# A change to a kernel

A Trainium2 kernel in raw Bass. Each change is traced through the code before it is run; then its result is given, and at the end why.

## The inputs

From the reference program:

~~~python
kernel_name = 'mk_cond_resid_d4_seqx_r4_f61d52'
~~~

The reference program's inputs, by name, type and shape:

~~~text
x: float32 [8, 256, 512]
cond_2048: float32 [8, 512]
L0_cond_Wq: float32 [256, 256]
L0_cond_Wk: float32 [256, 256]
L0_cond_Wv: float32 [256, 256]
L0_cond_b: float32 [1]
L1_cond_W_emb: float32 [512, 1024]
L1_cond_b_emb: float32 [1024]
L1_cond_g_norm: float32 [512]
L1_cond_W_qkv: float32 [512, 1536]
L1_cond_g_q: float32 [32]
L1_cond_g_k: float32 [32]
L1_cond_W_out: float32 [512, 512]
L2_cond_W_ih: float32 [512, 1536]
L2_cond_W_hh: float32 [512, 1536]
L2_cond_b_ih: float32 [1536]
L2_cond_b_hh: float32 [1536]
L3_cond_rms_weight: float32 [512]
L3_cond_Wk: float32 [512, 512]
L3_cond_Wo: float32 [512, 512]
L3_cond_ln_gamma: float32 [512]
L3_cond_ln_beta: float32 [512]
~~~

## The kernel

This version passes the check below. Parts that the changes do not touch are left out, as marked.

~~~python
# ... lines 1 to 4 stand in the diff
F16 = mybir.dt.float16
ALU = mybir.AluOpType
ACT = mybir.ActivationFunctionType
AX = mybir.AxisListType
P = 128
B, N, D = 8, 256, 512
H = 16
DH0 = N // H
DH1 = D // H
NC, DC = N // P, D // P
# ... lines 15 to 17 left out
TB = N // NB
EPS = 1e-6
QS = 32.0
LOGIT0 = 1.0 / (QS * QS * DH0 ** 0.5)
LOGIT1 = 1.0 / (QS * QS * DH1 ** 0.5)
ROW = 4096.0
# ... lines 24 to 28 left out
def build(nc, x, cond, Wq0, Wk0, Wv0, b0, W_emb, b_emb, g_norm, W_qkv, g_q, g_k, W_out,
          W_ih, W_hh, b_ih, b_hh, rms_w, Wk3, Wo3, gamma, beta, out):
    top = ExitStack()
    with top:
        def sem(name):
            return top.enter_context(nc.semaphore(name))
        def sb(ctx, name, shape, dt=F32):
            return ctx.enter_context(nc.sbuf_tensor(name, shape, dt))
        def scratch(name, shape, dt):
            return nc.dram_tensor(name, shape, dt, kind="Internal").ap()
# ... lines 39 to 41 left out
        pA, pB, pC, pD = [top.enter_context(nc.psum_tensor(f"bank_pair_{n}", [P, 2, 512], F32)) for n in "ABCD"]
        xT = sb(top, "xT", [P, DC, B, N])
        ident = sb(top, "ident", [P, P])
        condT = sb(top, "condT", [P, DC, B])
        rep = sb(top, "rep", [P, 2, H, D], F16)
        w_ih_ld = sem("w_ih_ld")
        attention(nc, sem, sb, x, cond, Wq0, Wk0, Wv0, b0, W_emb, b_emb, g_norm, W_qkv, g_q, g_k, W_out,
# ... lines 49 to 53 left out
        norm = (query_c, rms_c, beta_c, gamma_bc, sem("norm_ld"))
        norm_from = (cond, rms_w, beta, gamma)
        recurrence(nc, sem, sb, W_ih, W_hh, b_ih, b_hh, Wk3, Wo3, pA, pB, pC, pD, xT, ident, condT, rep, w_ih_ld, woT, block_sums,
                   norm, norm_from)
        block_attention(nc, sem, sb, out, pA, pB, pC, pD, xT, ident, key_weights(rep), woT, block_sums, norm)
# ... lines 59 to 63 left out
def attention(nc, sem, sb, x, cond, Wq0, Wk0, Wv0, b0, W_emb, b_emb, g_norm, W_qkv, g_q, g_k, W_out,
              mask_rows, parts0, parts1, pA, pB, pC, pD, xT, ident, condT, rep, W_ih, w_ih_ld):
    with ExitStack() as ctx:
        def t(name, shape, dt=F32):
            return sb(ctx, name, shape, dt)
        W0T = t("W0T", [P, 3, NC, N])
        wqkv = t("wqkv", [P, DC, 3 * D])
        wout = t("wout", [P, DC, D])
        film_scale = t("film_scale", [P, DC, B])
        film_shift = t("film_shift", [P, DC, B])
        head_ones = t("head_ones", [P, P])
        ones32 = t("ones32", [P, 32])
        row_const = t("row_const", [P, P], F16)
        gq = t("gq", [P, 1])
        gk = t("gk", [P, 1])
        xs = t("xs", [P, NC, D])
        mask_bc = t("mask_bc", [P, D])
        parts = t("parts", [P, 4, NC, D], F16)
# ... lines 82 to 86 left out
        q_rep = rep[:, 0, :, :]
        k_rep = rep[:, 1, :, :]
        v_aug = t("v_aug", [P, DC, H, 32])
        probs = [t(f"probs{n}", [P, 4, D]) for n in range(2)]
        head_max = t("head_max", [P, H * DC])
        max_row = t("max_row", [H * DC, P], F16)
# ... lines 93 to 102 left out
        hi1 = parts[:, 0:2, :, :].rearrange("p a c (e n) -> p a (c e) n", e=2)
        lo1 = parts[:, 2:4, :, :].rearrange("p a c (e n) -> p a (c e) n", e=2)
        q1_rep = t("q1_rep", [P, H, N], F16)
        k1_rep = t("k1_rep", [P, H, N], F16)
        max1_rows = t("max1_rows", [P, H, N], F16)
        v1 = t("v1", [P, NC, D])
        head_max1 = t("head_max1", [P, H * NC])
        max1_row = t("max1_row", [H * NC, P], F16)
        inv_sum = t("inv_sum", [P, N])
        tick = t("tick", [P, 1])
# ... lines 113 to 218 stand in the diff
                pe.wait_ge(c_w0, 48)
                for n in range(3):
                    for oc in range(NC):
                        for cc in range(NC):
                            last = nc.tensor.transpose((pA, pA, pB)[n][:, n % 2, cc * N + oc * P:cc * N + oc * P + P],
                                                       w0[n][:, oc, cc * P:cc * P + P], ident[:, :])
                last.then_inc(c_w0t, 1)
                pe.wait_ge(c_cond, 16)
# ... lines 227 to 242 stand in the diff
        s_ps, s_max, neg_max, max_ps, max_ok, st_ps, exp_ok, pv_ps, sums_ok, inv_ok, y_ok, x1_ok = (
            sem(n) for n in ("s_ps", "s_max", "neg_max", "max_ps", "max_ok", "st_ps", "exp_ok", "pv_ps", "sums_ok", "inv_ok", "y_ok", "x1_ok"))
        ss_ok, sse_ok, hln_ok, rstd_ok, xn_ok, xnT_ps, xnT_ok, qk_ps, sq_ok, hss_ps, hrs_ok, qn_ok, hi_ok, lo_ok, v1_ps, v1_ok = (
            sem(n) for n in ("ss_ok", "sse_ok", "hln_ok", "rstd_ok", "xn_ok", "xnT_ps", "xnT_ok", "qk_ps", "sq_ok", "hss_ps", "hrs_ok", "qn_ok",
                             "hi_ok", "lo_ok", "v1_ps", "v1_ok"))
        st_parts1, ld_rep1, s1_ps, s1_max, neg_max1, max1_ps, max1_ok, ld_max1, st1_ps, exp1_ok, pv1_ps, inv1_ok, log1_ok, oT_ok, res_ps, xT_ok = (
            sem(n) for n in ("st_parts1", "ld_rep1", "s1_ps", "s1_max", "neg_max1", "max1_ps", "max1_ok", "ld_max1", "st1_ps",
                             "exp1_ok", "pv1_ps", "inv1_ok", "log1_ok", "oT_ok", "res_ps", "xT_ok"))
        ticked, log0_ok, x1_last, ld_rep1_end = (sem(n) for n in ("ticked", "log0_ok", "x1_last", "ld_rep1_end"))
        block = ctx.enter_context(nc.Block())
        pair = [pA, pB]
        pair1 = [pC, pD]
        qk_bank = [pC[:, 0, :], pC[:, 1, :], pD[:, 1, :]]
# ... lines 256 to 258 left out
        def beside():
# ... lines 260 to 290 left out
            for u in free:
                yield "max", u
            yield "row", 0
            yield "out1", G - 1
        BESIDE = list(beside())
        ALONE0 = [("max", u) for u in range(U0)] + [("row", 0)]
        ALONE1 = [step for step in BESIDE if step[0] not in ("max", "row")]
        @block.sync
        def _(sp):
# ... lines 300 to 307 stand in the diff
                if not first:
                    sp.wait_ge(res_ps, b)
                sp.dma_start(x1[:, :, :], x[bass.ds(b, 1), :, :].rearrange("o (c p) d -> p (o c) d", p=P)).then_inc(ld_x1, 16)
            def spread(b, first=False):
                if not first:
                    sp.wait_ge(st_ps, b * U0)
                sp.dma_start(k_rep[64:67, :, :], mask_rows[bass.ds(b, 1), :, :].rearrange("o r t -> (o r) t").unsqueeze(1)
                             .broadcast_to([3, H, D])).then_inc(ld_rows, 16)
                for n, ready in enumerate((q_hi_ok, q_lo_ok, k_hi_ok, k_lo_ok)):
                    sp.wait_ge(ready, b + 1)
                    sp.dma_start(parts0[n].rearrange("(c h) d t -> (h d) c t", c=2), part[n][:, :, :]).then_inc(st_parts, 16)
                sp.wait_ge(st_parts, b * 64 + 64)
                for n, row in ((0, 0), (0, 32), (1, 16), (1, 48)):
                    sp.dma_start(q_rep[row:row + DH0, :, :], parts0[n].rearrange("h d t -> d h t")).then_inc(ld_rep, 16)
                for n, row in ((2, 0), (2, 16), (3, 32), (3, 48)):
                    sp.dma_start(k_rep[row:row + DH0, :, :], parts0[n].rearrange("h d t -> d h t")).then_inc(ld_rep, 16)
            def place_max(b):
                sp.wait_ge(max_ok, b + 1)
                sp.dma_start(q_rep[96:97, :, :].rearrange("o h (c t) -> o (h c) t", c=DC), max_row[:, :]).then_inc(ld_max, 16)
            def move_y(b):
                for g in range(G):
                    sp.wait_ge(y_ok, b * G + g + 1)
                    for j in range(4):
                        r = (4 * g + j) * DH0
                        sp.dma_start(y[r % P:r % P + DH0, r // P, :], y_pad[g % 2][32 * j:32 * j + DH0, :]).then_inc(ld_y[g % 2], 16)
            def spread1(e):
# ... lines 334 to 336 left out
                for n, chunks, rep1, rows, done in pieces:
                    c0, c1 = chunks[0], chunks[-1] + 1
                    sp.wait_ge(hi_ok, e * M8 + (n * DC + c1))
                    sp.wait_ge(lo_ok, e * M8 + (n * DC + c1))
                    for m, tile in enumerate((hi1, lo1)):
                        sp.dma_start(parts1[2 * n + m][4 * c0:4 * c1, :, :].rearrange("(c h) d t -> (h d) c t", h=4),
                                     tile[:, n, c0:c1, :]).then_inc(st_parts1, 16)
                    stored += 32
                    sp.wait_ge(st_parts1, e * 96 + stored)
                    for part1, row in rows:
                        sp.dma_start(rep1[row:row + DH1, 4 * c0:4 * c1, :], parts1[part1][4 * c0:4 * c1, :, :].rearrange("h d t -> d h t")).then_inc(done, 16)
# ... lines 348 to 355 stand in the diff
                move_y(e)
                spread(e + 1)
                spread1(e)
                place_max(e + 1)
                load_x1(e + 1)
            move_y(B - 1)
            sp.wait_ge(st_ps, B * U0)
            sp.dma_start(as_f32(rep)[:, 0:DC * 3 * D].rearrange("p (c n) -> p c n", c=DC),
                         W_ih.rearrange("(c p) n -> p c n", p=P)).then_inc(w_ih_ld, 16)
            spread1(B - 1)
        @block.tensor
        def _(pe):
            def project(b, first=False):
                pe.wait_ge(ld_x, b * 16 + 16)
                if not first:
                    pe.wait_ge(exp_ok, b * U0)
                for n, (bank, done) in enumerate(((pA, q_ps), (pB, k_ps))):
                    for oc in range(NC):
                        for c in range(NC):
                            last = nc.tensor.matmul(bank[:, oc, :], W0T[:, n, c, oc * P:oc * P + P], xs[:, c, :],
                                                    start=(c == 0), stop=(c == NC - 1))
                    last.then_inc(done, 1)
                if not first:
                    pe.wait_ge(y_ok, b * G)
                project_v(0)
            def project_v(half):
                for tc in range(2 * half, 2 * half + 2):
                    for c in range(NC):
                        last = nc.tensor.matmul(pC[:, tc // 2, (tc % 2) * N:(tc % 2) * N + N], xs[:, c, tc * P:tc * P + P],
                                                W0T[:, 2, c, :], start=(tc % 2 == 0 and c == 0), stop=(c == NC - 1),
                                                skip_group_check=True)
                if half == 1:
                    last.then_inc(v_ps, 1)
            def max_scores(b, u):
                if u == 0:
                    pe.wait_ge(ld_rep, b * 128 + 128)
                    pe.wait_ge(ld_rows, b * 16 + 16)
# ... lines 393 to 402 left out
            def max_to_row(b):
                pe.wait_ge(neg_max, b + 1)
                nc.tensor.matmul(pA[0:H * DC, 0, 0:P], head_max[:, :], ident[:, :], start=True, stop=True).then_inc(max_ps, 1)
            def attend(b, e=None):
# ... lines 407 to 409 left out
                pe.wait_ge(ld_max, b * 16 + 16)
# ... lines 411 to 452 left out
            def qk_chunk(e, m):
# ... lines 454 to 460 left out
                if m >= 1:
# ... lines 462 to 464 left out
                    nc.tensor.matmul(pD[:, 0, 0:N], head_ones[:, :], sq[(m - 1) % 2][:, :], start=True, stop=True).then_inc(hss_ps, 1)
# ... lines 466 to 475 left out
            def max1_scores(e, u):
# ... lines 477 to 485 left out
                for j in range(2):
                    for qc in range(NC):
                        last = nc.tensor.matmul(pair1[u % 2][:, j, qc * N:qc * N + N], q1_rep[:, 2 * u + j, qc * P:qc * P + P],
                                                k1_rep[:, 2 * u + j, :], start=(qc == 0), stop=(qc == NC - 1),
                                                skip_group_check=True)
                last.then_inc(s1_ps, 1)
            def max1_to_row(e):
                pe.wait_ge(neg_max1, e + 1)
                nc.tensor.matmul(pC[0:H * NC, 0, 0:P], head_max1[:, :], ident[:, :], start=True, stop=True).then_inc(max1_ps, 1)
            def scores1(e, h):
# ... lines 496 to 500 left out
                for kc in range(NC):
# ... lines 502 to 504 left out
                    last = nc.tensor.matmul(o, row_const[:, :], max1_rows[:, h, :], start=False, stop=True,
                                            skip_group_check=True)
                last.then_inc(st1_ps, 1)
            def weigh1(e, g):
# ... lines 509 to 511 left out
                for side in range(2):
                    for kc in range(NC):
                        for j in range(4):
                            h = 4 * g + j
                            v = ones32[:, :] if side else v1[:, kc, h * DH1:h * DH1 + DH1]
                            last = nc.tensor.matmul(pD[32 * j:32 * j + 32, g % 2, side * N:side * N + N], v,
                                                    probs[g % 2][:, j, kc * N:kc * N + N],
                                                    start=(side == 0 and kc == 0), stop=(kc == NC - 1), skip_group_check=True)
                last.then_inc(pv1_ps, 1)
            def residual(e, oc):
                if oc == 0:
                    pe.wait_ge(oT_ok, e * G + G)
                o = pD[:, oc // 2, (oc % 2) * N:(oc % 2) * N + N]
                for tc in range(NC):
                    nc.tensor.matmul(o[:, tc * P:tc * P + P], x1[:, tc, oc * P:oc * P + P], ident[:, :],
                                     start=(oc % 2 == 0 and tc == 0), stop=False, skip_group_check=True)
                for c in range(DC):
                    last = nc.tensor.matmul(o, wout[:, c, oc * P:oc * P + P], oT[:, c, :], start=False, stop=(c == DC - 1),
                                            skip_group_check=True)
                if oc == DC - 1:
                    last.then_inc(res_ps, 1)
            def steps(order, e, b):
                for kind, n in order:
                    if kind == "max":
                        max_scores(b, n)
                    elif kind == "row":
                        max_to_row(b)
                    elif kind == "qk":
                        qk_chunk(e, n)
                    elif kind == "v":
                        v_tokens(e, n)
                    elif kind == "max1":
                        max1_scores(e, n)
                    elif kind == "row1":
                        max1_to_row(e)
                    elif kind == "score1":
# ... lines 548 to 556 stand in the diff
                tokens(e)
                steps(BESIDE, e, e + 1)
                attend(e + 1, e)
            tokens(B - 1, last_one=True)
            steps(ALONE1, B - 1, None)
            for oc in range(DC):
                residual(B - 1, oc)
        @block.scalar
        def _(act):
            def q_parts(b):
                act.wait_ge(q_ps, b + 1)
                nc.scalar.activation(q_hi[:, :, :], pA[:, :, :], ACT.Copy, scale=QS).then_inc(q_hi_ok, 1)
            def kv_parts(b):
# ... lines 570 to 572 left out
                nc.scalar.activation(v_aug[:, :, :, 0:DH0], pC[:, :, :].rearrange("p a (b h d) -> p (a b) h d", b=2, d=DH0),
# ... lines 574 to 577 left out
            def attend(b):
                for u in range(U0):
# ... lines 580 to 582 left out
                    nc.scalar.activation(probs[u // 2 % 2][:, :, u % 2 * N:u % 2 * N + N],
# ... lines 584 to 599 left out
            def qk_chunk(e, m):
                def head_rms(m):
# ... lines 602 to 604 left out
                    nc.scalar.activation(head_rstd[m % 2][:, :], pD[:, 0, 0:N], ACT.Ln, bias=eps_h[:, 0:1]).then_inc(hln_ok, 1)
                    act.wait_ge(hln_ok, e * M8 + (m + 1))
                    nc.scalar.activation(head_rstd[m % 2][:, :], head_rstd[m % 2][:, :], ACT.Exp, scale=-0.5).then_inc(hrs_ok, 1)
                def hi_part(m):
                    if m == 0 and not isinstance(e, int):
                        act.wait_ge(st_parts, e * 64 + 128)
# ... lines 611 to 623 left out
            def inverse1(e, g):
# ... lines 625 to 627 left out
                nc.scalar.activation(inv_sum[:, :], pD[:, g % 2, N:2 * N], ACT.Ln).then_inc(log1_ok, 1)
                act.wait_ge(log1_ok, e * G + (g + 1))
                nc.scalar.activation(inv_sum[:, :], inv_sum[:, :], ACT.Exp, scale=-1.0).then_inc(inv1_ok, 1)
            def steps(order, e, b):
                for kind, n in order:
                    if kind == "row":
                        max_rows(b)
                    elif kind == "qk":
                        qk_chunk(e, n)
                    elif kind == "v" and n == NC * DC - 1:
                        act.wait_ge(v1_ps, e + 1)
                        nc.scalar.activation(v1[:, :, :], pD[:, :, :], ACT.Copy).then_inc(v1_ok, 1)
                    elif kind == "row1":
                        act.wait_ge(max1_ps, e + 1)
                        nc.scalar.activation(max1_row[:, :], pC[0:H * NC, 0, 0:P], ACT.Copy).then_inc(max1_ok, 1)
                    elif kind == "score1":
                        act.wait_ge(st1_ps, e * H + (n + 1))
                        if n == 0:
                            act.wait_ge(pv_ps, e * U0 + U0)
                        if n >= 8 and n % 4 == 0:
                            act.wait_ge(pv1_ps, e * G + (n // 4 - 1))
                        nc.scalar.activation(probs[(n // 4) % 2][:, n % 4, :], pC[:, n % 2, :], ACT.Exp, scale=LOGIT1).then_inc(exp1_ok, 1)
                    elif kind == "inv1":
                        inverse1(e, n)
# ... lines 652 to 664 left out
        def _(dve):
            def q_parts(b, first=False):
                dve.wait_ge(q_hi_ok, b + 1)
                nc.vector.scalar_tensor_tensor(out=q_lo[:, :, :], in0=pA[:, :, :], scalar=QS, in1=q_hi[:, :, :],
                                               op0=ALU.mult, op1=ALU.subtract).then_inc(q_lo_ok, 1)
                if not first:
                    add_last(b - 1)
                dve.wait_ge(ld_mask, b * 16 + 16)
# ... lines 673 to 677 left out
            def k_part(b):
                dve.wait_ge(kf_ok, b + 1)
                dve.wait_ge(k_hi_ok, b + 1)
                nc.vector.tensor_tensor(k_lo[:, :, :], kf[:, :, :], k_hi[:, :, :], ALU.subtract).then_inc(k_lo_ok, 1)
            def attend(b):
                for g in range(G):
# ... lines 684 to 687 left out
                    nc.vector.stream_shuffle(sums[:, :], pC[:, g % 2, :], [16 + n % 16 for n in range(32)]).then_inc(sums_ok, 1)
# ... lines 689 to 694 left out
                    nc.vector.tensor_tensor(y_pad[g % 2], pC[:, g % 2, :], sums[:, :], ALU.mult).then_inc(y_ok, 1)
            def add_last(e):
                for n in range(2):
                    dve.wait_ge(ld_y[n], e * 128 + 128)
                dve.wait_ge(ld_x1, e * 16 + 16)
                nc.vector.tensor_tensor(x1[:, NC - 1, :], x1[:, NC - 1, :], y[:, NC - 1, :], ALU.add).then_inc(x1_last, 1)
            def normalise(e):
                dve.wait_ge(rstd_ok, e + 1)
                for c in range(NC):
                    nc.vector.tensor_scalar(xn[:, c, :], x1[:, c, :], rstd[:, c:c + 1], D ** 0.5, ALU.mult, ALU.mult).then_inc(xn_ok, 1)
            def tokens(e):
                dve.wait_ge(xnT_ps, e + 1)
                for c in range(DC):
                    nc.vector.tensor_scalar(xnT[:, c, :], pD[:, c // 2, (c % 2) * N:(c % 2) * N + N],
                                            film_scale[:, c, bass.ds(e, 1)], film_shift[:, c, bass.ds(e, 1)],
                                            ALU.mult, ALU.add).then_inc(xnT_ok, 1)
            def qk_chunk(e, m):
                def lo_part(m):
                    dve.wait_ge(hi_ok, e * M8 + (m + 1))
                    nc.vector.tensor_tensor(lo1[:, m // DC, m % DC, :], qn[m % 2][:, :], hi1[:, m // DC, m % DC, :],
                                            ALU.subtract).then_inc(lo_ok, 1)
# ... lines 716 to 718 left out
                nc.vector.scalar_tensor_tensor(out=qn[m % 2][:, :], in0=qk_bank[m % 3][:, 0:N],
                                               scalar=(gq if m < DC else gk)[:, 0:1], in1=head_rstd[m % 2][:, :],
                                               op0=ALU.mult, op1=ALU.mult).then_inc(qn_ok, 1)
# ... lines 722 to 725 left out
            def steps(order, e, b):
                for kind, n in order:
                    if kind == "max":
                        dve.wait_ge(s_ps, b * U0 + (n + 1))
                        nc.vector.tensor_reduce(head_max[:, 2 * n:2 * n + 2], pair[n % 2][:, :, :], AX.X, ALU.max).then_inc(s_max, 1)
                    elif kind == "qk" and n >= 1:
                        qk_chunk(e, n - 1)
                    elif kind == "row":
                        dve.wait_ge(s_max, b * U0 + U0)
                        nc.vector.tensor_scalar(head_max[:, :], head_max[:, :], -1.0 / ROW, None, ALU.mult).then_inc(neg_max, 1)
                    elif kind == "max1":
                        dve.wait_ge(s1_ps, e * U1 + (n + 1))
                        nc.vector.tensor_reduce(head_max1[:, 4 * n:4 * n + 4], pair1[n % 2][:, :, :].rearrange("p j (q k) -> p (j q) k", q=NC),
                                                AX.X, ALU.max).then_inc(s1_max, 1)
                    elif kind == "row1":
                        dve.wait_ge(s1_max, e * U1 + U1)
                        nc.vector.tensor_scalar(head_max1[:, :], head_max1[:, :], -1.0 / ROW, None, ALU.mult).then_inc(neg_max1, 1)
                    elif kind == "out1":
                        dve.wait_ge(inv1_ok, e * G + (n + 1))
                        nc.vector.tensor_tensor(oT[:, n, :], pD[:, n % 2, 0:N], inv_sum[:, :], ALU.mult).then_inc(oT_ok, 1)
            def residual(e):
                dve.wait_ge(res_ps, e + 1)
# ... lines 748 to 756 stand in the diff
                normalise(e)
                k_part(e + 1)
                tokens(e)
                steps(BESIDE, e, e + 1)
                residual(e)
                attend(e + 1)
            add_last(B - 1)
            normalise(B - 1)
            tokens(B - 1)
            steps(ALONE1, B - 1, None)
# ... lines 767 to 772 stand in the diff
                    for n in range(2):
                        pool.wait_ge(ld_y[n], b * 128 + 64 * (c + 1))
                    nc.gpsimd.tensor_tensor(x1[:, c, :], x1[:, c, :], y[:, c, :], ALU.add).then_inc(x1_ok, 1)
def recurrence(nc, sem, sb, W_ih, W_hh, b_ih, b_hh, Wk3, Wo3, pA, pB, pC, pD, xT, ident, condT, rep, w_ld, woT, block_sums,
               norm, norm_from):
    with ExitStack() as ctx:
        def t(name, shape, dt=F32):
            return sb(ctx, name, shape, dt)
        w_in = [t(f"wih_{n}", [P, DC, 3 * D], F16) for n in ("hi", "lo")]
# ... lines 782 to 784 left out
        gi_rz = t("gi_rz", [P, N, 2 * DC, 2, B], F16)
        gi_n = t("gi_n", [P, N + 1, DC, B])
        x_part = t("x_part", [P, 2, DC, B, TB], F16)
        gi_f32 = t("gi_f32", [P, B, TB])
        spread16 = t("spread16", [P, P], F16)
        bias_in = t("bias_in", [P, MC])
        bias_hn = t("bias_hn", [P, DC, 2, B], F16)
        bias_f32 = t("bias_f32", [P, DC, B])
        state = [t(f"state{n}", [P, DC, B]) for n in range(2)]
        moving = t("moving", [P, DC, 2, B], F16)
# ... lines 795 to 812 left out
        w_ld2, b_ld, wi_hi, wi_lo, w_hi, w_lo, b_ok, h_ok, wko_ld, wT_ps, wT_ok, summed = (
            sem(n) for n in ("w_ld2", "b_ld", "wi_hi", "wi_lo", "w_hi", "w_lo", "b_ok", "h_ok", "wko_ld", "wT_ps", "wT_ok", "summed"))
        x_hi, x_lo, gi_ps, gi_out, gi_hi, gi_lo = (
            sem("gru_" + n) for n in ("x_hi", "x_lo", "gi_ps", "gi_out", "gi_hi", "gi_lo"))
        r_ps, n_ps, z_ps, r_sum, z_sum, r_ok, z_ok, n_mul, n_sum, n_ok, d_ok, zd_ok, hi_done, st_ok, lo_done = (
            sem("gru_" + n) for n in ("r_ps", "n_ps", "z_ps", "r_sum", "z_sum", "r_ok", "z_ok", "n_mul", "n_sum", "n_ok", "d_ok", "zd_ok", "hi_done", "st_ok",
                      "lo_done"))
        n_in, h_un, x_add, ticked = (sem("gru_" + n) for n in ("n_in", "h_un", "x_add", "ticked"))
# ... lines 821 to 852 left out
        def _(sp):
            sp.dma_start(bih_c[:, :], b_ih.rearrange("(c p) -> p c", p=P), allow_slow_non_contiguous=True).then_inc(b_ld, 16)
            sp.dma_start(bhh_c[:, :], b_hh.rearrange("(c p) -> p c", p=P), allow_slow_non_contiguous=True).then_inc(b_ld, 16)
# ... lines 856 to 859 left out
            cond, rms_w, beta, gamma = norm_from
            for tile, row in zip(columns, (cond[1:2, :].rearrange("a n -> (a n)"), rms_w, beta)):
                sp.dma_start(tile[:, :], row.rearrange("(c p) -> p c", p=P), allow_slow_non_contiguous=True).then_inc(norm_ld, 16)
            sp.dma_start(gamma_bc[:, :], gamma.rearrange("(a n) -> a n", a=1).broadcast_to([P, D])).then_inc(norm_ld, 16)
        @block.tensor
        def _(pe):
# ... lines 866 to 871 left out
            def step(step, j, blk, begins=False):
# ... lines 873 to 895 left out
                for part in range(2):
                    for ps, first, done in ((pR, 0, r_ps), (pN, 2 * DC, n_ps), (pZ, DC, z_ps)):
                        gate(ps, first, part, CHUNKS[1]).then_inc(done, 1)
# ... lines 899 to 932 left out
        def _(act):
# ... lines 934 to 942 left out
            def step(step, j, blk, begins=False):
                for kind, part in (("r", 0), ("z", 0), ("r", 1), ("n", 0), ("n", 1), ("z", 1)):
                    src, dst, ready, done = {"r": (r_pre, r_gate, r_sum, r_ok), "z": (z_pre, z_gate, z_sum, z_ok),
# ... lines 946 to 951 left out
            def evacuate(blk, m, bank, is_n, first=False):
                act.wait_ge(gi_ps, blk * MC + m + 1)
                src = bank.rearrange("p (b t) -> p b t", b=B)
                if is_n:
                    dst = gi_n[:, bass.ts(blk, TB), bass.ds(m - RZ, 1), :].rearrange("p t o b -> p b (t o)")
                    nc.scalar.activation(dst, src, ACT.Identity, bias=bias_in[:, bass.ds(m, 1)], scale=GS / WS).then_inc(gi_out, 1)
                else:
# ... lines 959 to 961 left out
                    nc.scalar.activation(dst, src, ACT.Identity, bias=bias_in[:, bass.ds(m, 1)], scale=IS / WS).then_inc(gi_hi, 1)
                    nc.scalar.activation(gi_f32[:, :, :], src, ACT.Identity, bias=bias_in[:, bass.ds(m, 1)], scale=IS / WS).then_inc(gi_out, 1)
# ... lines 964 to 970 left out
        def _(dve):
            dve.wait_ge(b_ld, 32)
            nc.vector.tensor_tensor(bias_in[:, 0:RZ], bih_c[:, 0:RZ], bhh_c[:, 0:RZ], ALU.add).then_inc(b_ok, 1)
            nc.vector.tensor_scalar(bias_in[:, RZ:], bih_c[:, RZ:], GS, None, ALU.mult).then_inc(b_ok, 1)
            nc.vector.tensor_scalar(bias_f32[:, :, :], bhh_c[:, RZ:].unsqueeze(2).broadcast_to([P, DC, B]), IS, None, ALU.mult).then_inc(b_ok, 1)
            nc.vector.tensor_scalar(spread16[:, :], ident[:, :], GS / IS, None, ALU.mult).then_inc(b_ok, 1)
            dve.wait_ge(b_ok, 3)
            nc.vector.tensor_scalar(bias_in[:, 0:RZ], bias_in[:, 0:RZ], IS, None, ALU.mult).then_inc(b_ok, 1)
            nc.vector.tensor_copy(bias_hn[:, :, 0, :], bias_f32[:, :, :]).then_inc(b_ok, 1)
            dve.wait_ge(b_ok, 6)
            nc.vector.tensor_tensor(bias_hn[:, :, 1, :], bias_f32[:, :, :], bias_hn[:, :, 0, :], ALU.subtract).then_inc(b_ok, 1)
            nc.vector.tensor_scalar(state[1][:, :, :], condT[:, :, :], HS, None, ALU.mult).then_inc(h_ok, 1)
            for part in range(2):
                nc.vector.tensor_scalar(moving[:, SLICE[part], 0, :], condT[:, SLICE[part], :], HS, None, ALU.mult).then_inc(hi_done, 1)
            dve.wait_ge(h_ok, 1)
            for part in range(2):
                dve.wait_ge(hi_done, part + 1)
                nc.vector.tensor_tensor(moving[:, SLICE[part], 1, :], state[1][:, SLICE[part], :], moving[:, SLICE[part], 0, :],
                                        ALU.subtract).then_inc(lo_done, 1)
            for n, (w, his, los) in enumerate(((w_in, wi_hi, wi_lo), (w_part, w_hi, w_lo))):
                for k in range(DC):
                    dve.wait_ge(his, k + 1)
                    nc.vector.scalar_tensor_tensor(out=w[1][:, k, :], in0=staged[n][:, k, :], scalar=WS, in1=w[0][:, k, :],
                                                   op0=ALU.mult, op1=ALU.subtract).then_inc(los, 1)
# ... lines 995 to 999 left out
            def step(step, j, blk, begins=False):
                old, new = state[1 - j % 2], state[j % 2]
                def sum_r(part):
                    dve.wait_ge(r_ps, step * 2 + (part + 1))
                    nc.vector.tensor_reduce(r_pre[:, SLICE[part], :], halves(pR[part]), AX.X, ALU.add).then_inc(r_sum, 1)
                def sum_z(part):
                    dve.wait_ge(z_ps, step * 2 + (part + 1))
                    nc.vector.tensor_reduce(z_pre[:, SLICE[part], :], halves(pZ[part]), AX.X, ALU.add).then_inc(z_sum, 1)
                def mul_n(part):
                    dve.wait_ge(n_ps, step * 2 + (part + 1))
                    dve.wait_ge(r_ok, step * 2 + (part + 1))
                    nc.vector.tensor_tensor(n_terms[:, SLICE[part], 0:2, :], pN[part].rearrange("p (c s b) -> p c s b", s=2, b=B),
                                            r_gate[:, SLICE[part], :].unsqueeze(2).broadcast_to([P, len(CHUNKS[part]), 2, B]),
                                            ALU.mult).then_inc(n_mul, 1)
                def sum_n(part):
# ... lines 1015 to 1017 left out
                    nc.vector.tensor_reduce(n_pre[:, SLICE[part], :], n_terms[:, SLICE[part], :, :].rearrange("p c s b -> p c b s"), AX.X,
                                            ALU.add).then_inc(n_sum, 1)
                def difference(part):
                    dve.wait_ge(n_ok, step * 2 + (part + 1))
                    nc.vector.scalar_tensor_tensor(out=diff[:, SLICE[part], :], in0=cand[:, SLICE[part], :], scalar=-HS,
                                                   in1=old[:, SLICE[part], :], op0=ALU.mult, op1=ALU.add).then_inc(d_ok, 1)
# ... lines 1024 to 1058 left out
        def _(pool):
            def split(blk, k):
                src = xT[:, bass.ds(k, 1), :, bass.ts(blk, TB)].rearrange("p o b t -> p (o b) t")
# ... lines 1062 to 1105 left out
        def t(name, shape, dt=F32):
            return sb(ctx, name, shape, dt)
# ... lines 1108 to 1320 left out
~~~

## The check

Each version is built for the chip and then run in the instruction-level simulator with its race detector on. The run must end, and the outputs must be finite and agree with the reference within bounds. A version can fail by a data race, a semaphore race, a deadlock, NaN or inf, wrong values, a read of memory that it has not written, or a refusal by the build. The simulator fills memory that was never written with NaN and refuses most reads of bytes that still belong to an earlier tile.

## Change 1, to the kernel above

~~~diff
--- before.py
+++ after.py
@@ -1,4 +1,5 @@
 from contextlib import ExitStack
+import numpy as np
 import concourse.bass as bass
 from concourse import mybir
 F32 = mybir.dt.float32
@@ -113,106 +114,69 @@
         eps_d = t("eps_d", [P, 1])
         eps_h = t("eps_h", [P, 1])
         oT = t("oT", [P, DC, N])
+        wemb = [p[:, :, :].rearrange("p a b -> p (a b)").rearrange("p (c n) -> p c n", c=2) for p in probs]
+        bemb_c = t("bemb_c", [P, 2 * DC])
+        gn_c = t("gn_c", [P, DC])
+        film = t("film", [P, 2 * DC, B])
+        bcol = t("bcol", [P, 1])
+        bcol16 = t("bcol16", [P, 1], F16)
+        low_sel = t("low_sel", [P, 1])
+        brow = t("brow", [P, 1])
+        c_cond, c_w0, c_emb, c_bias, c_vec, c_big, ld_x = (sem(n) for n in ("c_cond", "c_w0", "c_emb", "c_bias", "c_vec", "c_big", "ld_x"))
+        c_zero, c_fill, c_diag, c_rows, c_rows_out, c_gains = (sem(n) for n in ("c_zero", "c_fill", "c_diag", "c_rows", "c_rows_out", "c_gains"))
+        c_w0t, c_condt, c_copied, c_film, c_film_out, c_b, c_later = (
+            sem(n) for n in ("c_w0t", "c_condt", "c_copied", "c_film", "c_film_out", "c_b", "c_later"))
         with ExitStack() as prep:
             w0 = [w[:, :].rearrange("p (c n) -> p c n", c=NC) for w in (y_pad[0], y_pad[1], sums)]
             cond_sb = mask_bc[0:B, :]
             rows = y[0:B, :, :].rearrange("p a b -> p (a b)").bitcast(F16)[:, 0:3 * D].rearrange("p (r d) -> p r d", r=3)
-            wemb = [p[:, :, :] for p in probs]
-            bemb_c = sb(prep, "bemb_c", [P, 2 * DC])
-            gn_c = sb(prep, "gn_c", [P, DC])
-            bcol = sb(prep, "bcol", [P, 1])
-            bcol16 = sb(prep, "bcol16", [P, 1], F16)
-            low_sel = sb(prep, "low_sel", [P, 1])
-            brow = sb(prep, "brow", [P, 1])
-            film = sb(prep, "film", [P, 2 * DC, B])
-            c_cond, c_w0, c_emb, c_bias, c_vec, c_big = (sem(n) for n in ("c_cond", "c_w0", "c_emb", "c_bias", "c_vec", "c_big"))
-            c_zero, c_fill, c_diag, c_rows, c_rows_out, c_gains = (sem(n) for n in ("c_zero", "c_fill", "c_diag", "c_rows", "c_rows_out", "c_gains"))
-            c_w0t, c_w0t_out, c_condt, c_condt_out, c_film, c_film_out, c_b = (
-                sem(n) for n in ("c_w0t", "c_w0t_out", "c_condt", "c_condt_out", "c_film", "c_film_out", "c_b"))
             block = prep.enter_context(nc.Block())
             @block.sync
             def _(sp):
-                sp.dma_start(cond_sb, cond).then_inc(c_cond, 16)
                 for n, w in enumerate((Wq0, Wk0, Wv0)):
                     sp.dma_start(w0[n], w.rearrange("(c p) n -> p c n", p=P)).then_inc(c_w0, 16)
+                sp.dma_start(cond_sb, cond).then_inc(c_cond, 16)
+                sp.dma_start(xs[:, :, :], x[bass.ds(0, 1), :, :].rearrange("o (c p) d -> p (o c) d", p=P)).then_inc(ld_x, 16)
                 we = W_emb.rearrange("(c p) n -> p c n", p=P)
                 for n in range(2):
-                    sp.dma_start(wemb[n].rearrange("p a b -> p (a b)").rearrange("p (c n) -> p c n", c=2),
-                                 we[:, 2 * n:2 * n + 2, :]).then_inc(c_emb, 16)
-                sp.dma_start(wqkv[:, :, :], W_qkv.rearrange("(c p) n -> p c n", p=P)).then_inc(c_big, 16)
-                sp.dma_start(wout[:, :, :], W_out.rearrange("(c p) n -> p c n", p=P)).then_inc(c_big, 16)
+                    sp.dma_start(wemb[n], we[:, 2 * n:2 * n + 2, :]).then_inc(c_emb, 16)
                 sp.wait_ge(c_rows, 2)
                 sp.dma_start(mask_rows, rows[:, :, :]).then_inc(c_rows_out, 16)
-                sp.wait_ge(c_rows_out, 16)
-                sp.wait_ge(c_big, 32)
             @block.scalar
             def _(act):
                 nc.scalar.preload_act_table_set("natural_log_exp_and_others")
             @block.gpsimd
             def _(pool):
-                pool.dma_start(bcol[65:66, :], b0.rearrange("(a n) -> a n", a=1)).then_inc(c_bias, 16)
-                pool.dma_start(bcol[66:67, :], b0.rearrange("(a n) -> a n", a=1)).then_inc(c_bias, 16)
-                pool.dma_start(bemb_c[:, :], b_emb.rearrange("(c p) -> p c", p=P), allow_slow_non_contiguous=True).then_inc(c_vec, 16)
-                pool.dma_start(gn_c[:, :], g_norm.rearrange("(c p) -> p c", p=P), allow_slow_non_contiguous=True).then_inc(c_vec, 16)
-                for j in range(4):
-                    pool.dma_start(gq[32 * j:32 * j + 32, :], g_q.rearrange("(p a) -> p a", a=1)).then_inc(c_vec, 16)
-                    pool.dma_start(gk[32 * j:32 * j + 32, :], g_k.rearrange("(p a) -> p a", a=1)).then_inc(c_vec, 16)
-                pool.wait_ge(c_zero, 4)
+                pool.wait_ge(c_zero, 2)
                 pool.affine_select(out=ident[:, :], in_=ident[:, :], compare_op=ALU.not_equal, fill=1.0,
                                    base=0, pattern=[[-1, P]], channel_multiplier=1).then_inc(c_diag, 1)
                 pool.affine_select(out=low_sel[:, :], in_=low_sel[:, :], compare_op=ALU.not_equal, fill=1.0,
                                    base=-66, pattern=[[0, 1]], channel_multiplier=1).then_inc(c_diag, 1)
-                pool.wait_ge(c_vec, 160)
+                for row in (65, 66):
+                    pool.dma_start(bcol[row:row + 1, :], b0.rearrange("(a n) -> a n", a=1)).then_inc(c_bias, 16)
+                nc.gpsimd.memset(k_rep[:, :, :].bitcast(F32), 0.0).then_inc(c_fill, 1)
             @block.vector
             def _(dve):
-                for tile in (ident, head_ones, row_const, low_sel):
+                for tile in (ident, low_sel, head_ones, row_const):
                     nc.vector.memset(tile[:, :], 0.0).then_inc(c_zero, 1)
-                nc.vector.memset(q_rep[:, :, :].bitcast(F32), 0.0).then_inc(c_b, 1)
-                nc.vector.memset(k_rep[:, :, :].bitcast(F32), 0.0).then_inc(c_b, 1)
-                nc.vector.memset(max1_rows[:, :, :].bitcast(F32), 0.0).then_inc(c_fill, 1)
                 nc.vector.memset(ones32[:, :], 1.0).then_inc(c_fill, 1)
                 nc.vector.memset(eps_d[:, :], D * EPS).then_inc(c_fill, 1)
                 nc.vector.memset(eps_h[:, :], DH1 * EPS).then_inc(c_fill, 1)
-                nc.vector.memset(v_aug[:, :, :, :], 1.0).then_inc(c_fill, 1)
+                nc.vector.memset(bcol[64:65, :], ROW).then_inc(c_fill, 1)
                 dve.wait_ge(c_zero, 4)
                 nc.vector.memset(row_const[0:1, :], ROW).then_inc(c_fill, 1)
                 for j in range(4):
                     nc.vector.memset(head_ones[32 * j:32 * j + 32, 32 * j:32 * j + 32], 1.0).then_inc(c_fill, 1)
+                nc.vector.memset(q_rep[:, :, :].bitcast(F32), 0.0).then_inc(c_fill, 1)
                 dve.wait_ge(c_cond, 16)
                 nc.vector.tensor_scalar(rows[:, 0, :], cond_sb[:, :], MASKED, -MASKED, ALU.mult, ALU.add).then_inc(c_rows, 1)
                 nc.vector.tensor_copy(rows[:, 1:3, :], cond_sb[:, :].unsqueeze(1).broadcast_to([B, 2, D])).then_inc(c_rows, 1)
-                dve.wait_ge(c_vec, 160)
-                nc.vector.tensor_scalar(gq[:, :], gq[:, :], QS * DH1 ** 0.5, None, ALU.mult).then_inc(c_gains, 1)
-                nc.vector.tensor_scalar(gk[:, :], gk[:, :], QS * DH1 ** 0.5, None, ALU.mult).then_inc(c_gains, 1)
-                dve.wait_ge(c_b, 2)
-                nc.vector.memset(k_rep[96:97, :, :], ROW).then_inc(c_b, 1)
-                nc.vector.memset(bcol[64:65, :], ROW).then_inc(c_b, 1)
-                dve.wait_ge(c_bias, 32)
-                dve.wait_ge(c_b, 4)
-                dve.wait_ge(c_diag, 2)
-                nc.vector.tensor_copy(bcol16[64:67, :], bcol[64:67, :]).then_inc(c_b, 1)
-                dve.wait_ge(c_b, 5)
-                nc.vector.tensor_tensor(brow[64:67, :], bcol16[64:67, :], low_sel[64:67, :], ALU.mult).then_inc(c_b, 1)
-                dve.wait_ge(c_b, 6)
-                nc.vector.tensor_tensor(brow[64:67, :], bcol[64:67, :], brow[64:67, :], ALU.subtract).then_inc(c_b, 1)
-                dve.wait_ge(c_b, 7)
-                nc.vector.tensor_scalar(q_rep[64:67, :, :], q_rep[64:67, :, :], brow[64:67, 0:1], None, ALU.add).then_inc(c_b, 1)
                 dve.wait_ge(c_w0t, 1)
                 for n in range(3):
                     src = (pA, pA, pB)[n][:, n % 2, :].rearrange("p (c o) -> p c o", c=NC)
-                    last = nc.vector.tensor_copy(W0T[:, n, :, :], src)
-                last.then_inc(c_w0t_out, 1)
+                    nc.vector.tensor_copy(W0T[:, n, :, :], src).then_inc(c_copied, 1)
                 dve.wait_ge(c_condt, 1)
-                nc.vector.tensor_copy(condT[:, :, :], pC[:, 0, 0:DC * B].rearrange("p (c b) -> p c b", c=DC)).then_inc(c_condt_out, 1)
-                dve.wait_ge(c_film, 1)
-                nc.vector.tensor_tensor(film[:, :, :], pD[:, 0, 0:2 * DC * B].rearrange("p (c b) -> p c b", c=2 * DC),
-                                        bemb_c[:, :].unsqueeze(2).broadcast_to([P, 2 * DC, B]), ALU.add).then_inc(c_film_out, 1)
-                dve.wait_ge(c_film_out, 1)
-                nc.vector.tensor_scalar(film_scale[:, :, :], film[:, 0:DC, :], 1.0, None, ALU.add).then_inc(c_film_out, 1)
-                nc.vector.tensor_copy(film_shift[:, :, :], film[:, DC:, :]).then_inc(c_film_out, 1)
-                dve.wait_ge(c_film_out, 3)
-                nc.vector.tensor_tensor(film_scale[:, :, :], film_scale[:, :, :],
-                                        gn_c[:, :].unsqueeze(2).broadcast_to([P, DC, B]), ALU.mult).then_inc(c_film_out, 1)
+                nc.vector.tensor_copy(condT[:, :, :], pC[:, 0, 0:DC * B].rearrange("p (c b) -> p c b", c=DC)).then_inc(c_copied, 1)
             @block.tensor
             def _(pe):
                 pe.wait_ge(c_diag, 1)
@@ -227,16 +191,8 @@
                 for c in range(DC):
                     last = nc.tensor.transpose(pC[:, 0, c * B:c * B + B], cond_sb[:, c * P:c * P + P], ident[0:B, 0:B])
                 last.then_inc(c_condt, 1)
-                pe.wait_ge(c_condt_out, 1)
-                pe.wait_ge(c_emb, 32)
-                for m in range(2 * DC):
-                    for k in range(DC):
-                        w = wemb[k // 2].rearrange("p a b -> p (a b)").rearrange("p (c n) -> p c n", c=2)
-                        last = nc.tensor.matmul(pD[:, 0, m * B:m * B + B], w[:, k % 2, m * P:m * P + P], condT[:, k, :],
-                                                start=(m == 0 and k == 0), stop=(k == DC - 1), skip_group_check=True)
-                last.then_inc(c_film, 1)
-        ld_x, ld_x1, ld_mask, ld_rows, st_parts, ld_rep, ld_max = (
-            sem(n) for n in ("ld_x", "ld_x1", "ld_mask", "ld_rows", "st_parts", "ld_rep", "ld_max"))
+        ld_x1, ld_mask, ld_rows, st_parts, ld_rep, ld_max = (
+            sem(n) for n in ("ld_x1", "ld_mask", "ld_rows", "st_parts", "ld_rep", "ld_max"))
         ld_y = [sem(f"ld_y{n}") for n in range(2)]
         q_ps, k_ps, v_ps, q_hi_ok, q_lo_ok, kf_ok, k_hi_ok, k_lo_ok, v_ok = (
             sem(n) for n in ("q_ps", "k_ps", "v_ps", "q_hi_ok", "q_lo_ok", "kf_ok", "k_hi_ok", "k_lo_ok", "v_ok"))
@@ -300,8 +256,7 @@
             def load_x(b, first=False):
                 if not first:
                     sp.wait_ge(v_ps, b)
-                sp.dma_start(xs[:, :, :], x[bass.ds(b, 1), :, :].rearrange("o (c p) d -> p (o c) d", p=P)).then_inc(ld_x, 16)
-                if not first:
+                    sp.dma_start(xs[:, :, :], x[bass.ds(b, 1), :, :].rearrange("o (c p) d -> p (o c) d", p=P)).then_inc(ld_x, 16)
                     sp.wait_ge(kf_ok, b)
                 sp.dma_start(mask_bc[:, :], cond[bass.ds(b, 1), :].broadcast_to([P, D])).then_inc(ld_mask, 16)
             def load_x1(b, first=False):
@@ -348,8 +303,11 @@
                 sp.wait_ge(max1_ok, e + 1)
                 sp.dma_start(max1_rows[0:1, :, :].rearrange("o h (c t) -> o (h c) t", c=NC), max1_row[:, :]).then_inc(ld_max1, 16)
             load_x(0, first=True)
+            sp.wait_ge(c_rows_out, 16)
+            spread(0, first=True)
             load_x1(0, first=True)
-            spread(0, first=True)
+            sp.dma_start(wqkv[:, :, :], W_qkv.rearrange("(c p) n -> p c n", p=P)).then_inc(c_big, 16)
+            sp.dma_start(wout[:, :, :], W_out.rearrange("(c p) n -> p c n", p=P)).then_inc(c_big, 16)
             place_max(0)
             with sp.Fori(0, B - 1) as e:
                 load_x(e + 1)
@@ -548,9 +506,23 @@
                         scores1(e, n)
                     elif kind == "weigh1":
                         weigh1(e, n)
+            def film_chunk(m):
+                for k in range(DC):
+                    last = nc.tensor.matmul(pD[:, 0, m * B:m * B + B], wemb[k // 2][:, k % 2, m * P:m * P + P], condT[:, k, :],
+                                            start=(m == 0 and k == 0), stop=(k == DC - 1), skip_group_check=True)
+                last.then_inc(c_film, 1)
             project(0, first=True)
             project_v(1)
-            steps(ALONE0, None, 0)
+            pe.wait_ge(c_emb, 32)
+            for m in range(DC):
+                film_chunk(m)
+            pe.wait_ge(c_b, 4)
+            for n, (kind, u) in enumerate(ALONE0):
+                steps([(kind, u)], None, 0)
+                if n % DC == DC - 1 and n < DC * DC:
+                    film_chunk(DC + n // DC)
+            pe.wait_ge(c_later, 3)
+            pe.wait_ge(c_big, 32)
             attend(0)
             with pe.Fori(0, B - 1) as e:
                 project(e + 1)
@@ -748,9 +720,29 @@
                 dve.wait_ge(oT_ok, e * G + G)
                 nc.vector.tensor_tensor(xT[:, :, bass.ds(e, 1), :].rearrange("p c o t -> p c (o t)"),
                                         pD[:, :, :].rearrange("p a (b t) -> p (a b) t", b=2), oT[:, :, :], ALU.add).then_inc(xT_ok, 1)
+            dve.wait_ge(c_bias, 32)
+            nc.vector.tensor_copy(bcol16[64:67, :], bcol[64:67, :]).then_inc(c_b, 1)
+            dve.wait_ge(c_b, 1)
+            nc.vector.tensor_tensor(brow[64:67, :], bcol16[64:67, :], low_sel[64:67, :], ALU.mult).then_inc(c_b, 1)
+            dve.wait_ge(c_b, 2)
+            nc.vector.tensor_tensor(brow[64:67, :], bcol[64:67, :], brow[64:67, :], ALU.subtract).then_inc(c_b, 1)
+            dve.wait_ge(c_b, 3)
+            nc.vector.tensor_scalar(q_rep[64:67, :, :], q_rep[64:67, :, :], brow[64:67, 0:1], None, ALU.add).then_inc(c_b, 1)
             q_parts(0, first=True)
             k_part(0)
             steps(ALONE0, None, 0)
+            dve.wait_ge(c_vec, 160)
+            dve.wait_ge(c_film, 2 * DC)
+            nc.vector.tensor_tensor(film[:, :, :], pD[:, 0, 0:2 * DC * B].rearrange("p (c b) -> p c b", c=2 * DC),
+                                    bemb_c[:, :].unsqueeze(2).broadcast_to([P, 2 * DC, B]), ALU.add).then_inc(c_film_out, 1)
+            dve.wait_ge(c_film_out, 1)
+            nc.vector.tensor_scalar(film_scale[:, :, :], film[:, 0:DC, :], 1.0, None, ALU.add).then_inc(c_film_out, 1)
+            nc.vector.tensor_copy(film_shift[:, :, :], film[:, DC:, :]).then_inc(c_film_out, 1)
+            dve.wait_ge(c_film_out, 3)
+            nc.vector.tensor_tensor(film_scale[:, :, :], film_scale[:, :, :],
+                                    gn_c[:, :].unsqueeze(2).broadcast_to([P, DC, B]), ALU.mult).then_inc(c_film_out, 1)
+            nc.vector.tensor_scalar(gq[:, :], gq[:, :], QS * DH1 ** 0.5, None, ALU.mult).then_inc(c_gains, 1)
+            nc.vector.tensor_scalar(gk[:, :], gk[:, :], QS * DH1 ** 0.5, None, ALU.mult).then_inc(c_gains, 1)
             attend(0)
             with dve.Fori(0, B - 1) as e:
                 q_parts(e + 1)
@@ -767,6 +759,15 @@
             residual(B - 1)
         @block.gpsimd
         def _(pool):
+            pair_of_rows = float(np.array([ROW, ROW], np.float16).view(np.float32)[0])
+            nc.gpsimd.memset(v_aug[:, :, :, DH0:], 1.0).then_inc(c_later, 1)
+            for tile, v in ((bemb_c, b_emb), (gn_c, g_norm)):
+                pool.dma_start(tile[:, :], v.rearrange("(c p) -> p c", p=P), allow_slow_non_contiguous=True).then_inc(c_vec, 16)
+            nc.gpsimd.memset(k_rep[96:97, :, :].bitcast(F32), pair_of_rows).then_inc(c_later, 1)
+            nc.gpsimd.memset(max1_rows[:, :, :].bitcast(F32), 0.0).then_inc(c_later, 1)
+            for j in range(4):
+                for tile, v in ((gq, g_q), (gk, g_k)):
+                    pool.dma_start(tile[32 * j:32 * j + 32, :], v.rearrange("(p a) -> p a", a=1)).then_inc(c_vec, 16)
             with pool.Fori(0, B) as b:
                 pool.wait_ge(ld_x1, b * 16 + 16)
                 for c in range(NC - 1):
~~~

### Trace

1. Hunks in order.
- H1: imports numpy.
- H2: `wemb` (alias of `probs`), `bemb_c`, `gn_c`, `film`, `bcol`, `bcol16`, `low_sel`, `brow` move from `prep` to `ctx`. New semaphores are `c_copied` and `c_later`; `ld_x` is declared earlier. SP adds the `xs` load and loses `wqkv`, `wout` and the waits `c_rows_out`, `c_big`. Pool loses the vector DMAs and `c_vec` wait, waits `c_zero` 2 and gains the `k_rep` memset. DVE loses the bias rows, film, gains and the memsets of `v_aug`, `max1_rows`, `k_rep`.
- H3: the film matmuls (pD bank 0) leave prep PE.
- H4: `load_x(first)` loads only `mask_bc`.
- H5: SP order becomes `c_rows_out` wait, `spread(0)`, `load_x1(0)`, `wqkv`, `wout`, `place_max(0)`.
- H6: PE `film_chunk`, interleaved with `ALONE0`; waits `c_emb`, `c_b`, `c_later`, `c_big`.
- H7: main DVE gets the bias rows, film and gains.
- H8: main Pool gets three memsets (`c_later`) and ten DMAs (`c_vec`).

2. Block boundary. The passing code has main PE read `W0T` with no wait on `c_w0t_out`, and its prep SP ends with `sp.wait_ge(c_rows_out, 16)` and `c_big` 32. These lines are consistent with a boundary that orders engine instructions but not DMAs still in flight. The Trainium skill does not say what the boundary does. DMAs that now cross it, each with its waiter:
- `xs`: `pe.wait_ge(ld_x, b * 16 + 16)`.
- `wemb`: `pe.wait_ge(c_emb, 32)`.
- `mask_rows`: `sp.wait_ge(c_rows_out, 16)` ahead of `spread(0)`.
- `bcol`: `dve.wait_ge(c_bias, 32)`.
All four have a wait on the full count before their first reader.

3. Prep, within the block. The memset order is `ident, low_sel, head_ones, row_const`, so `c_zero` 2 covers the two tiles that Pool's `affine_select` touches. The Trainium skill, page "PSUM — Partial Sum Buffer", gives the VectorE queue as strict FIFO and engine-attached increments as firing on completion. `bcol[64:65]` (DVE) and rows 65, 66 (DMA) are disjoint partitions. Pool's `k_rep` memset and DVE's `q_rep` memset are the two halves of `rep`. `c_fill` has no printed waiter, so mixed increments meet no wait. `cond_sb` is `mask_bc[0:B]`; its readers are engine instructions of prep, behind `c_cond` 16, and the `mask_bc` load comes in the next block.

4. `ld_x` counts. The prep load gives 16 for b=0. `load_x(1)` waits `v_ps` 1, gives 32, and `project(1)` waits 32; b=7 waits 128. `v_ps` 1 follows PE's wait on 16, so only one load is in flight at a time.

5. The `mask_rows` store reads `rows`, an alias of `y[0:B]`. `y` is next written by `move_y(0)`, issued by SP after `c_rows_out` 16. Ordered.

6. `load_x1(0)` now follows `spread(0)`. `spread(0)` waits on `q_hi_ok`, `q_lo_ok`, `k_hi_ok`, `k_lo_ok`. `q_parts(0, first=True)` skips `add_last`, so none of these needs `ld_x1`. DVE's new head waits `c_bias`, issued in prep. No cycle. `place_max(0)` waits `max_ok` 1, from `max_to_row(0)`, which PE issues before `c_later` and `c_big`; both big loads are issued before that SP wait.

7. Film on PE. H=16 and `head_max[:, 2n:2n+2]` over 64 columns give U0=32, so `ALONE0` has 33 entries. Chunks 0 to 3 run first; n=3, 7, 11, 15 give chunks 4, 5, 6, 7; n=19 fails `n < 16`. `c_film` ends at 8, equal to `2 * DC`. Only m=0, k=0 starts; chunks use columns 8m to 8m+8 of pD bank 0. Does another start clear those bits? `max` uses `pair` = pA, pB, `max_to_row` uses pA, `project_v` uses pC. Lines 393 to 402 are left out; DVE's reduce reads `pair[n % 2]`, which fixes the banks. pD is untouched.

8. `wemb` aliases `probs`. ACT's `attend(0)` writes `probs` after scores from PE's `attend(0)`, which waits `ld_max` 16 ← `max_ok` ← `max_ps` on `max_to_row`, a matmul issued after chunk 7. The Trainium skill, page "TensorE: Matmul & The Clock Gate", states that matmuls complete in program order. The reads are finished.

9. DVE's film read of pD bank 0 waits `c_film` 8. The next PE write to pD could be in `attend(0)` or `tokens(0)`; those lines are left out. `attend(0)` without `e` shows pC as its output (`sums`, `y_pad` read pC). `normalise(0)` on DVE comes after the film read, and `xn_ok` feeds the pD transposes that `xnT_ps` reports. `film_scale` is read in DVE `tokens(0)` and `gq`, `gk` in `qk_chunk`, each behind later DVE ops and waits such as `q_hi_ok`, `xnT_ps`, which depend on DVE's `y_ok` and `xn_ok`, incremented after those writes.

10. `c_vec`: 2 + 8 DMAs, 160, waited at the full count by DVE only. `c_b`: fresh count 1 to 4 on DVE, each read-after-write behind its wait; PE waits 4 before any `max` step reads `q_rep[64:67]`. In `spread` and `place_max` SP writes `q_rep` rows 0 to 63 and 96, disjoint from these.

11. `v_aug`. Pool writes `[..., DH0:]`, columns 16 to 31; ACT writes `0:DH0`. Disjoint bytes, together the whole tile. PE reads it in `attend(0)`, after `c_later` 3. `max1_rows` is read in `scores1`, later, and its row 0 DMA waits `max1_ok`, downstream of that wait.

12. `k_rep[96:97]`. Previously written in prep; now written by Pool in the main block, and `pe.wait_ge(c_later, 3)` stands after the `ALONE0` loop. Do the `max` matmuls read partition 96 of `k_rep`? The operand slices are in lines 393 to 402, left out. The printed evidence: steady-state `place_max(e + 1)` writes `q_rep[96]` after `max_ok`, and during the `max` steps for b+1 that row holds the maximum of b. A contraction including row 96 would add ROW times that stale value to the scores, so the passing code fits a max pass over fewer rows, although a full-width read is not excluded by a printed line. If it is full width, the Pool memset and PE's read are unordered: `q_ps`, `ld_rep`, `c_b` carry no Pool increment, and `c_vec` reaches DVE only after `ALONE0`. The constant is two F16 4096 values, 0x6C006C00, a finite normal float32; the slice is 8192 F16, 4096 words, start partition 96.

13. Space. The moved tiles total about 8×4 + 4×4 + 256 + 14 bytes per partition and had room during prep alongside the earlier `ctx` tiles; growth is small.

14. Weighing. Counts agree, every crossing DMA has its wait, and no cycle appears. No printed line shows a fault. The riskiest new access is Pool's write of `k_rep[96:97]`, closed for `attend(0)` by `pe.wait_ge(c_later, 3)` and for the `max` steps only by the unseen slice; a data race there is the leading alternative, followed by pD in step 9. The forecast is a pass.

Verdict before the run: it passes the check (chance of passing: 62 in 100).

### Result

The version failed with a data race.

~~~text
RaceCondition: Serialization hazard (Pool instruction with Q7 core 6 writing SBUF partitions 96-111 then Pool instruction with Q7 core 0 writing SBUF partitions 96-111): the earlier instruction is Pool instruction #11 and engine Pool is only synchronized with Pool instructions through #10 when the current instruction issues; two Q7 cores both reading, or both writing, the same 16 SBUF partitions at the same time can corrupt data and hang the Pool engine (seen on trn2 hardware). Make the Pool engine wait for the earlier instruction's completion before it issues the current one.
Earlier instruction:
I-3235 :  PL Memset out=[dt.float32@v_aug_set+16:[[2048, 128], [32, 64], [1, 16]]] mode=Const constant=1065353216  update:S[c_later]++1
Current instruction:
I-3238 :  PL Memset out=[dt.float32@rep_set+790528:[[8192, 1], [1, 4096]]] mode=Const constant=1811966976  update:S[c_later]++1
~~~

## Trying a fix

The message pairs two Pool memsets that increment `c_later`. The earlier one, on `v_aug[:, :, :, DH0:]`, covers 128 partitions from 0, so Q7 core 6 writes 96-111. The current one, on `k_rep[96:97, :, :]`, starts at partition 96; cores are counted from that start, so core 0 serves the same sixteen. Pool is synchronized only through #10 and the earlier memset is #11: change 1 put no wait between them. The `max1_rows` memset behind them repeats the slip in reverse, core 0 and then core 6. A repair has to make Pool wait for each memset's completion before the next: counts 1 and 2 of `c_later`. Waiting in place keeps the order and the move to Pool. The other printed Pool compute operands start at partition 0.

~~~diff
--- before.py
+++ after.py
@@ -764,5 +764,7 @@
             for tile, v in ((bemb_c, b_emb), (gn_c, g_norm)):
                 pool.dma_start(tile[:, :], v.rearrange("(c p) -> p c", p=P), allow_slow_non_contiguous=True).then_inc(c_vec, 16)
+            pool.wait_ge(c_later, 1)
             nc.gpsimd.memset(k_rep[96:97, :, :].bitcast(F32), pair_of_rows).then_inc(c_later, 1)
+            pool.wait_ge(c_later, 2)
             nc.gpsimd.memset(max1_rows[:, :, :].bitcast(F32), 0.0).then_inc(c_later, 1)
             for j in range(4):
~~~

The waits at 1 and 2 count only completed Pool memsets, and each later increment is ordered after the wait before it. The total stays 3, which PE still awaits, and neither wait depends on another engine, so no cycle arises. No tile or semaphore is added. The remaining risk is a fault that the early stop hid: the left-out `max` slices may include partition 96 of `k_rep`, or the film accesses to `pD` may meet an unseen access. Both are less likely than a pass. Chance of passing: 84 in 100.

The patched version passed the check.

The run confirms that two Pool waits clear the report and that nothing else failed; it was not on a chip. The patch cures the fault. It gives up the overlap of each `c_later` memset with the next, and the eight `gq` and `gk` loads are now issued only after count 2. The two waits ran together, so the need for the second rests on the code. Waits are not the only possible repair, as "has to" above suggests: with the `k_rep[96:97]` memset on another engine, the two memsets left on Pool would both start at partition 0, and each core would keep its own partitions. The move to Pool stays.

## Why change 1 failed

The deciding rule comes from the message: two Q7 cores must not both write the same 16 partitions at the same time, and it makes no exception for different tiles. The Trainium skill, page "GPSIMD Engine Reference", states that consecutive Pool instructions are no barrier between cores. The two `pool.dma_start` calls between the memsets supply no wait either.

In the earlier kernel these memsets ran on VectorE in prep, so no Q7 core took part in them. The message reports corruption and hangs on trn2 hardware, so a chip is at risk.

The trace in hindsight. No step compared the three Pool memsets with each other. Step 11 closed `v_aug` on "Disjoint bytes, together the whole tile", and step 12 tested `k_rep[96:97]` only against PE's readers, though it noted "start partition 96". Neither asked whether program order on Pool orders its writes. Step 14's "No printed line shows a fault" is false.

Step 9's link from `q_hi_ok` to `y_ok` rests on no printed line: `project` waits `y_ok` only after the matmuls that raise `q_ps`, and the waits in PE's `attend`, which runs before it, are left out apart from the one on `ld_max`.

The counts in steps 4, 7, 10 and 13 recount correctly. The two risks ranked in step 14, `pe.wait_ge(c_later, 3)` standing after `ALONE0` and the pD read, are unchanged in the patched version, where the detector raised neither.

To carry over. When compute work moves to GpSimd, compare each Pool compute instruction with the earlier ones whose completion Pool has not waited for. Count the cores from each operand's start partition. Where two different cores would both read, or both write, the same 16 partitions, look for a Pool wait on the earlier instruction's completion, even if the tiles are different.
